# A change to a kernel

A Trainium2 kernel in Tile. Each change is traced through the code before it is run; then its result is given, and at the end why.

## The inputs

From the reference program:

~~~python
kernel_name = 'mk_decoder_preln_d4_seqx_r8_669df8'
~~~

The reference program's inputs, by name, type and shape:

~~~text
x: float32 [8, 128, 256]
ctx_1024: float32 [8, 128, 128]
fside_BxSx2_0: float32 [8, 128, 2]
mask_BxS2_bf1: bool [8, 128]
L0_attn_Wq: float32 [256, 256]
L0_attn_bq: float32 [256]
L0_attn_Wk: float32 [256, 256]
L0_attn_bk: float32 [256]
L0_attn_Wv: float32 [256, 256]
L0_attn_bv: float32 [256]
L0_attn_Wp: float32 [256, 256]
L0_attn_bp: float32 [256]
L0_xattn_Wq: float32 [256, 256]
L0_xattn_Wkv: float32 [128, 512]
L0_xattn_Wout: float32 [256, 256]
L0_xattn_bout: float32 [256]
L0_ffn_gate_w: float32 [1024, 256]
L0_ffn_gate_b: float32 [1024]
L0_ffn_val_w: float32 [1024, 256]
L0_ffn_val_b: float32 [1024]
L0_ffn_out_w: float32 [256, 1024]
L0_ffn_out_b: float32 [256]
L1_attn_W_q: float32 [256, 256]
L1_attn_W_kv: float32 [256, 256]
L1_attn_W_o: float32 [256, 256]
L1_xattn_Wq: float32 [256, 2048]
L1_xattn_Wk: float32 [128, 2048]
L1_xattn_Wv: float32 [128, 2048]
L1_xattn_Wo: float32 [2048, 256]
L1_xattn_gq: float32 [128]
L1_xattn_gk: float32 [128]
L1_ffn_w_gate: float32 [256, 8]
L1_ffn_w1: float32 [8, 256, 512]
L1_ffn_w3: float32 [8, 256, 512]
L1_ffn_w2: float32 [8, 512, 256]
L2_attn_w_qkv: float32 [256, 768]
L2_attn_w_out: float32 [256, 256]
L2_attn_decay_param: float32 [16]
L2_xattn_Wq: float32 [256, 256]
L2_xattn_bq: float32 [256]
L2_xattn_Wk: float32 [128, 256]
L2_xattn_bk: float32 [256]
L2_xattn_Wv: float32 [128, 256]
L2_xattn_bv: float32 [256]
L2_xattn_Wkv_dca: float32 [128, 512]
L2_xattn_bkv_dca: float32 [512]
L2_xattn_qn_w: float32 [16]
L2_xattn_qn_b: float32 [16]
L2_xattn_kn_w: float32 [16]
L2_xattn_kn_b: float32 [16]
L2_xattn_kn_dca_w: float32 [16]
L2_xattn_kn_dca_b: float32 [16]
L2_xattn_Wo: float32 [256, 256]
L2_xattn_bo: float32 [256]
L2_ffn_W_base: float32 [256, 256]
L2_ffn_b_base: float32 [256]
L2_ffn_A_s: float32 [256, 16]
L2_ffn_B_s: float32 [16, 256]
L2_ffn_A_r: float32 [6, 256, 16]
L2_ffn_B_r: float32 [6, 16, 256]
L2_ffn_W_router: float32 [256, 6]
L2_ffn_b_router: float32 [6]
L3_attn_W_in: float32 [256, 8512]
L3_attn_conv_w: float32 [4352, 4]
L3_attn_conv_b: float32 [4352]
L3_attn_A: float32 [64]
L3_attn_D: float32 [64]
L3_attn_dt_bias: float32 [64]
L3_attn_norm_w: float32 [4096]
L3_attn_W_out: float32 [4096, 256]
L3_xattn_Wq: float32 [256, 2048]
L3_xattn_Wk: float32 [128, 1024]
L3_xattn_Wv: float32 [128, 1024]
L3_xattn_Wo: float32 [2048, 256]
L3_ffn_down_w: float32 [256, 128]
L3_ffn_down_b: float32 [128]
L3_ffn_up_w: float32 [128, 256]
L3_ffn_up_b: float32 [256]
L3_ffn_router_w: float32 [256, 8]
L3_ffn_router_b: float32 [8]
L3_ffn_shared_w1: float32 [128, 128]
L3_ffn_shared_b1: float32 [128]
L3_ffn_shared_w2: float32 [128, 128]
L3_ffn_shared_b2: float32 [128]
L3_ffn_core_w: float32 [256, 256]
L3_ffn_core_b: float32 [256]
L3_ffn_e0_w1: float32 [128, 128]
L3_ffn_e0_b1: float32 [128]
L3_ffn_e0_w2: float32 [128, 128]
L3_ffn_e0_b2: float32 [128]
L3_ffn_e1_w1: float32 [128, 256]
L3_ffn_e1_b1: float32 [256]
L3_ffn_e1_w2: float32 [256, 128]
L3_ffn_e1_b2: float32 [128]
L3_ffn_e2_w1: float32 [128, 384]
L3_ffn_e2_b1: float32 [384]
L3_ffn_e2_w2: float32 [384, 128]
L3_ffn_e2_b2: float32 [128]
L3_ffn_e3_w1: float32 [128, 512]
L3_ffn_e3_b1: float32 [512]
L3_ffn_e3_w2: float32 [512, 128]
L3_ffn_e3_b2: float32 [128]
L3_ffn_e4_w1: float32 [128, 128]
L3_ffn_e4_b1: float32 [128]
L3_ffn_e4_w2: float32 [128, 128]
L3_ffn_e4_b2: float32 [128]
L3_ffn_e5_w1: float32 [128, 256]
L3_ffn_e5_b1: float32 [256]
L3_ffn_e5_w2: float32 [256, 128]
L3_ffn_e5_b2: float32 [128]
L3_ffn_e6_w1: float32 [128, 384]
L3_ffn_e6_b1: float32 [384]
L3_ffn_e6_w2: float32 [384, 128]
L3_ffn_e6_b2: float32 [128]
L3_ffn_e7_w1: float32 [128, 512]
L3_ffn_e7_b1: float32 [512]
L3_ffn_e7_w2: float32 [512, 128]
L3_ffn_e7_b2: float32 [128]
~~~

## The kernel

This version passes the check below. Parts that the changes do not touch are left out, as marked.

~~~python
from contextlib import ExitStack
from itertools import groupby
import concourse.bass as bass
import concourse.tile as tile
from concourse import mybir
from concourse._compat import with_exitstack
F32 = mybir.dt.float32
BF16 = mybir.dt.bfloat16
U8 = mybir.dt.uint8
U32 = mybir.dt.uint32
I32 = mybir.dt.int32
AF = mybir.ActivationFunctionType
ALU = mybir.AluOpType
AX = mybir.AxisListType
P = 128
B = 8
S = 128
D = 256
NC = D // P
T = B * S
# ... lines 21 to 27 left out
C_ID, C_LE, C_GT, C_CAUS, C_BO16, C_ONES = 0, 128, 256, 384, 512, 640
C_HM16, C_HM8, C_IOTA, C_COST, C_FREQ, C_NST = 768, 776, 792, 800, 808, 812
# ... lines 30 to 34 left out
def mm(nc, out, pairs):
    for i, (lhsT, rhs) in enumerate(pairs):
        nc.tensor.matmul(out, lhsT, rhs, start=(i == 0), stop=(i == len(pairs) - 1))
class Ctx:
# ... lines 39 to 51 left out
    def mmt(self, shape=(P, 512), dtype=F32):
        return self.psum(shape, dtype, "mm", 4)
    def trt(self, shape=(P, 4, P), dtype=F32):
        return self.psum(shape, dtype, "tr", 2)
    def ot(self, shape=(P, D)):
        return self.psum(shape, F32, "o", 2)
    def pot(self):
        return self.psum((P, 4, P), F32, "po", 1)
    def banks(self, scores=None):
# ... lines 61 to 63 left out
        self.ps = self.bank.enter_context(
            self.tc.tile_pool(name=f"ps{self.turn}", bufs=2, space=bass.MemoryType.PSUM, reuse_waits="tile")
# ... lines 66 to 68 left out
    def weights(self, pack, rows=None):
# ... lines 70 to 81 left out
    def exp_table(self, keep=True):
        ins = self.nc.scalar.preload_act_table_set("natural_log_exp_and_others")
        if keep:
            self.tc.keep_in_program_order(ins)
# ... lines 86 to 89 left out
        nc.scalar.activation(out, t, AF.Exp, scale=-0.5)
# ... lines 91 to 97 left out
    def norm(self, bias=None):
        nc, x = self.nc, self.x
        stats = self.sm.tile([P, B, 6], F32, name="ln_stats")
        mv = self.sm.tile([P, B, 2], F32, name="ln_mv")
        rstd = self.sm.tile([P, B], F32, name="ln_rstd")
        for b in range(B):
            nc.vector.bn_stats(stats[:, b, :], x[:, b, :])
            nc.vector.bn_aggr(mv[:, b, :], stats[:, b, :])
        var = self.sm.tile([P, B], F32, name="ln_var")
        nc.vector.tensor_scalar(var, mv[:, :, 1], 1e-05, None, ALU.add)
        self.exp_table()
        self.rsqrt(rstd, var)
        xn = self.xp.tile([P, B, D], F32, name="xn", bufs=1)
        xnT = self.xp.tile([P, NC, T], F32, name="xnT", bufs=1)
        for b in range(B):
            nc.vector.tensor_scalar(
                xn[:, b, :], x[:, b, :], mv[:, b, 0:1], rstd[:, b : b + 1], ALU.subtract, ALU.mult
            )
            if bias is not None:
                nc.gpsimd.tensor_tensor(x[:, b, :], x[:, b, :], bias, ALU.add)
        for g in range(2):
            for c in range(NC):
                pt = self.trt()
                for j in range(4):
                    nc.tensor.transpose(pt[:, j, :], xn[:, 4 * g + j, c * P : (c + 1) * P], self.ident)
                self.evac(xnT[:, c, g * 512 : (g + 1) * 512], pt.rearrange("p j t -> p (j t)"))
        return xn, xnT
    def add_x(self, b, y):
        self.nc.vector.tensor_tensor(self.x[:, b, :], y, self.x[:, b, :], ALU.add)
def tok(b):
    return slice(b * S, (b + 1) * S)
def scores(k, psc, q, kb):
    for r in range(4):
        rows = slice(32 * r, 32 * r + 32)
# ... lines 132 to 138 left out
        pt = k.trt()
# ... lines 140 to 142 left out
def l0_attn(k):
# ... lines 144 to 148 left out
    _, xnT = k.norm(bp)
    H, HD = 16, 16
    with k.tc.tile_pool(name="l0a", bufs=2) as wk_:
        qT = wk_.tile([P, NC, T], F32, name="qT", bufs=1)
# ... lines 153 to 160 left out
        for g in range(2):
            ts_ = slice(g * 512, (g + 1) * 512)
            for o in range(NC):
                pm = k.mmt()
                mm(nc, pm, [(wq[:, c, o * P : (o + 1) * P], xnT[:, c, ts_]) for c in range(NC)])
                nc.scalar.activation(qT[:, o, ts_], pm, AF.Identity, bias=bq[:, o : o + 1])
                pm = k.mmt()
# ... lines 168 to 174 left out
        for b in range(B):
            pv = k.ot()
            mm(nc, pv, [(xnT[:, c, tok(b)], wv[:, c, :]) for c in range(NC)])
            for o in range(NC):
                cs = slice(o * P, (o + 1) * P)
# ... lines 180 to 187 left out
        S_, PO, OS, PB, OB, PY = {}, {}, {}, {}, {}, {}
# ... lines 189 to 216 left out
        def divided(b):
            pb = PB[b].rearrange("p g (r e) -> p g r e", e=32)
            rec = k.sm.tile([P, 4, 4], F32, name="rec")
            nc.vector.reciprocal(rec, pb[:, :, :, HD])
            ob = OB[b] = wk_.tile([P, NC, 4, 2, HD], F32, name="ob")
            for o in range(NC):
                js = slice(2 * o, 2 * o + 2)
                nc.vector.tensor_tensor(
                    ob[:, o].rearrange("p r j d -> p j r d"),
                    pb[:, js, :, 0:HD],
                    rec[:, js, :].unsqueeze(3).to_broadcast([P, 2, 4, HD]),
                    ALU.mult,
                )
        def project(b):
            ov = OB[b].rearrange("p o r j d -> p (o r j d)").rearrange("p (t s) -> p s t", s=2)
            py = PY[b] = k.ot()
            mm(nc, py, [(ov[:, s_, :], wp[:, s_, :]) for s_ in range(2)])
# ... lines 234 to 252 left out
        pt = k.trt()
        for r in range(4):
            k.nc.tensor.transpose(pt[:, r, :], src(g)[:, r, :], k.ident)
        out.append(wk_.tile([P, 4, P], F32, name="pT", bufs=5))
# ... lines 257 to 267 left out
def in_step(k, n, *stages):
    with k.tc.manual_schedule():
        for t in range(n + max(lag for lag, _ in stages)):
            for lag, f in stages:
                if 0 <= t - lag < n:
                    f(t - lag)
def l0_xattn(k):
# ... lines 275 to 278 left out
    wo = w[:, 1024:1536].rearrange("p (c n) -> p c n", c=NC)
    _, xnT = k.norm(r[:, 0:256])
    H, HD = 32, 8
    with k.tc.tile_pool(name="l0x", bufs=2) as wk_, ExitStack() as inner:
# ... lines 283 to 301 left out
        qT = wk_.tile([P, NC, T], F32, name="qT", bufs=1)
# ... lines 303 to 328 left out
        for b0 in range(0, B, n):
# ... lines 330 to 339 left out
            ts_ = slice(b0 * S, (b0 + n) * S)
# ... lines 341 to 357 left out
        wk_ = inner.enter_context(k.tc.tile_pool(name="l0xa", bufs=2, reuse_waits="tile"))
        k.banks({"tr": 3, "po": 1})
        SC, PT = {}, {}
        S_, PO, OS, PB, OB, OT, PY = {}, {}, {}, {}, {}, {}, {}
# ... lines 362 to 390 left out
        def values(u):
# ... lines 392 to 395 left out
            for j, pT in enumerate(PT.pop(u)):
                for r in range(4):
                    nc.tensor.matmul(
# ... lines 399 to 403 left out
                        skip_group_check=True,
                    )
        def last(f):
            return lambda u: f(u // NC) if u % NC else None
# ... lines 408 to 411 left out
        def divided(b):
            pb = PB[b].rearrange("p j (r o e) -> p j r o e", r=4, o=NC)
            rec = k.sm.tile([P, 4, 4, NC], F32, name="rec32")
            nc.vector.reciprocal(rec, pb[:, :, :, :, HD])
            ob = OB[b] = wk_.tile([P, NC, 4, 4, HD], F32, name="ob")
            for o in range(NC):
                nc.vector.tensor_tensor(
                    ob[:, o].rearrange("p r j d -> p j r d"),
                    pb[:, :, :, o, 0:HD],
                    rec[:, :, :, o].unsqueeze(3).to_broadcast([P, 4, 4, HD]),
                    ALU.mult,
                )
# ... lines 424 to 430 left out
        def project(b):
            PY[b] = k.ot()
            mm(nc, PY[b], [(OT[b][:, c, :], wo[:, c, :]) for c in range(NC)])
# ... lines 434 to 439 left out
def l0_ffn(k):
# ... lines 441 to 444 left out
    with k.tc.tile_pool(name="l0f", bufs=2) as wk_:
# ... lines 446 to 462 left out
        wo = wb[:, 2, :].rearrange("p (c n) -> p c n", c=8)
        for _ in range(4):
# ... lines 465 to 502 left out
        for b in range(B):
            next(pieces)
            h = wk_.tile([P, FF], F32, name="h")
            for n in range(2):
                cs = slice(n * 512, (n + 1) * 512)
# ... lines 508 to 533 left out
            py = k.ot()
            mm(nc, py, [(hT[:, c, :], wo[:, c, :]) for c in range(8)])
            nc.vector.scalar_tensor_tensor(x[:, b, :], py, gh, x[:, b, :], ALU.mult, ALU.add)
def l1_attn(k):
# ... lines 538 to 541 left out
    H, HD = 16, 16
    with k.tc.tile_pool(name="l1a", bufs=2) as wk_:
# ... lines 544 to 546 left out
        for dst, l, rr in ((wqf, wqn, fwd), (wkf, wkn, fwd), (wof, invT, woT)):
            for o in range(NC):
                pm = k.ot()
                mm(nc, pm, [(l[:, c, o * P : (o + 1) * P], rr[:, c, :]) for c in range(NC)])
                k.evac(dst[:, o, :], pm)
        _, xnT = k.norm()
        G = 4
        for b0 in range(0, B, G):
            qk = []
            for wt, nm in ((wqf, "qf"), (wkf, "kf")):
                f = wk_.tile([P, G, D], F32, name=nm)
                for i in range(G):
                    pm = k.ot()
# ... lines 560 to 570 left out
            q, kv = qk
            cum = wk_.tile([P, G, D], F32, name="cum")
            for i in range(0, G, 2):
                pm = k.mmt()
# ... lines 575 to 590 left out
            for i in range(G):
                zT = wk_.tile([P, NC, P], F32, name="zT")
                turned(k, z[:, i, :], lambda g0, m: zT, NC)
                py = k.ot()
                mm(nc, py, [(zT[:, c, :], wof[:, c, :]) for c in range(NC)])
                k.add_x(b0 + i, py)
def folds(k, pool):
    nc = k.nc
    def tile_(shape, name):
        return pool.tile([P, *shape], F32, name=name, bufs=2)
# ... lines 601 to 613 left out
    for name, to, wv_at, wo_at, kv in (("p4", k.wvo1, 1536, 2048, KV_ALL), ("p10", k.wvo3, 1280, 1536, KV_HALF)):
        n = max(kv) + 1
        for hg in range(4):
# ... lines 617 to 621 left out
            for g in range(2):
                pm = k.mmt((P, 2, D))
# ... lines 624 to 629 left out
    for hg in range(4):
# ... lines 631 to 633 left out
        for c in range(NC):
            pm = k.mmt((P, 4, P))
# ... lines 636 to 641 left out
class Heads:
# ... lines 643 to 645 left out
    def bank(self, tag, shape=(P, 4, P), bufs=1):
        return self.k.ps.tile(list(shape), F32, tag=tag, name="ps_" + tag, bufs=bufs)
    def sbuf(self, name, bufs=1):
# ... lines 649 to 651 left out
        pt = self.bank("tr", bufs=2)
# ... lines 653 to 663 left out
    def output(self, u):
        k = self.k
        b, hg = divmod(u, 4)
        if hg == 0:
            self.po[b] = self.bank("o", (P, D), 2)
        uT = self.uT.pop(u)
        for j in range(4):
            k.nc.tensor.matmul(
                self.po[b], uT[:, j, :], self.wvo[:, 4 * hg + j, :], start=hg + j == 0, stop=hg + j == 6
            )
        if hg == 3:
            k.add_x(b, self.po.pop(b))
def l1_xattn(k):
# ... lines 677 to 682 left out
    with (
        k.tc.tile_pool(name="l1x", bufs=2, reuse_waits="tile") as wk_,
        k.tc.tile_pool(name="l1xw", bufs=1, reuse_waits="tile") as wp,
    ):
# ... lines 687 to 695 left out
        _, xnT = k.norm()
        k.banks()
        h = Heads(k, wk_, wvo)
        Q, K, R, QN, KN, QT, KT, SC = ({} for _ in range(8))
        def queries(u):
            b, hg = divmod(u, 4)
            Q[u] = h.bank("q")
            mm(nc, Q[u], [(xnT[:, c, tok(b)], wq[:, hg, c, :]) for c in range(NC)])
        def keys(u):
            b, hg = divmod(u, 4)
            K[u] = h.bank("k")
            mm(nc, K[u], [(k.ctxT[:, b, :], wkk[:, hg, :])])
# ... lines 708 to 738 left out
        def soften(u):
# ... lines 740 to 745 left out
            sums = k.sm.tile([P, 4], F32, name="sums")
# ... lines 747 to 771 left out
def softmax_small(k, lg, probs):
# ... lines 773 to 776 left out
    nc.vector.tensor_tensor(lg, lg, mx.unsqueeze(2).to_broadcast([P, B, n]), ALU.subtract)
    nc.scalar.activation(lg, lg, AF.Exp)
    nc.vector.tensor_reduce(mx, lg, AX.X, ALU.add)
    nc.vector.reciprocal(mx, mx)
    nc.vector.tensor_tensor(probs, lg, mx.unsqueeze(2).to_broadcast([P, B, n]), ALU.mult)
EXPERTS, CHOICES = 8, 2
BLOCKS = (CHOICES * T + EXPERTS * (P - 1)) // P
# ... lines 784 to 792 left out
def places(k, pool, hots):
    nc = k.nc
    E = EXPERTS
    def small(name, shape, dtype=F32):
        return pool.tile([P, *shape], dtype, name=name, bufs=1)
    m = small("m_to", (B, E))
    nc.vector.tensor_tensor(m, hots[0], hots[1], ALU.add)
    before = small("m_before", (B + 1, E))
# ... lines 801 to 803 left out
    pr = k.ot((P, B * E + E))
    mm(
        nc, pr[:, 0 : B * E],
        [
            (k.c[:, C_LE : C_LE + P], m.rearrange("p b e -> p (b e)")),
# ... lines 809 to 813 left out
    full = small("m_full", (8,))
    nc.vector.tensor_scalar(full, iota, float(P), None, ALU.mult)
    more = small("m_more", (E, 8))
# ... lines 817 to 822 left out
    n = small("m_n", (E,))
    nc.vector.tensor_reduce(n, more, AX.X, ALU.add)
    ends = small("m_ends", (E,))
    ones = k.ones[:, 0:E]
    nc.vector.tensor_tensor_scan(ends, ones, n, 0.0, ALU.mult, ALU.add)
    first = small("m_first", (E,))
    nc.vector.tensor_tensor(first, ends, n, ALU.subtract)
    nc.vector.tensor_scalar(first, first, float(P), -1.0, ALU.mult, ALU.add)
    at = small("m_at", (B, E))
# ... lines 832 to 837 left out
    place = small("m_place", (CHOICES, B))
    for c in range(CHOICES):
        t = small(f"m_t{c}", (B, E))
        nc.vector.tensor_tensor(t, at, hots[c], ALU.mult)
        nc.vector.tensor_reduce(place[:, c, :], t, AX.X, ALU.add)
    idx = small("m_idx", (CHOICES, B), U32)
    nc.vector.tensor_copy(idx, place)
    count = small("m_count", (BLOCKS,))
# ... lines 846 to 848 left out
    past = small("m_past", (BLOCKS, E))
# ... lines 850 to 857 left out
    whose = small("m_whose", (BLOCKS,), I32)
    nc.vector.tensor_copy(whose, count)
    return idx, whose
def l1_ffn(k):
    nc, a = k.nc, k.a
    E, I = EXPERTS, 512
    w1, w3 = k.moe_w or moe_weights(k)
    with k.tc.tile_pool(name="l1f", bufs=2, reuse_waits="tile") as wk_:
# ... lines 866 to 870 left out
        xn, xnT = k.norm()
        pl = k.ot((P, B, 8))
        for b in range(B):
            mm(nc, pl[:, b, :], [(xnT[:, c, tok(b)], wg[:, c, :]) for c in range(NC)])
# ... lines 875 to 882 left out
        for c in range(CHOICES):
            for b in range(B):
# ... lines 885 to 890 left out
                for other in sent:
                    k.tc.declare_no_dep(ins.ins, other.ins, reason="rows go to different places")
                sent.append(ins)
        k.banks()
        XT, H, HT = {}, {}, {}
        def bank(tag, shape, bufs=1):
            return k.ps.tile(list(shape), F32, tag=tag, name="ps_" + tag, bufs=bufs)
        def fetch(i):
# ... lines 899 to 901 left out
            for c in range(NC):
                nc.tensor.transpose(pt[:, c, :], xs[:, c * P : (c + 1) * P], k.ident)
# ... lines 904 to 906 left out
        def up(i):
            at = WH[i] = nc.tensor.value_load(whose[0:1, i : i + 1], min_val=0, max_val=(E - 1) * 1024)
            xT = XT.pop(i)
# ... lines 910 to 917 left out
        def turn(i):
            pt = bank("t", (P, 4, P))
            h = H.pop(i)
            for c in range(4):
                nc.tensor.transpose(pt[:, c, :], h[:, c, :], k.ident)
            HT[i] = wk_.tile([P, 4, P], F32, name="hT")
            nc.scalar.copy(HT[i], pt)
        def down(i):
            at = WH.pop(i)
            hT = HT.pop(i)
            py = bank("y", (P, D))
            mm(nc, py, [(hT[:, c, :], w2[:, bass.ds(at + c * D, D)]) for c in range(4)])
            y = wk_.tile([P, D], F32, name="y")
            nc.vector.tensor_copy(y, py)
            nc.sync.dma_start(k.rows_out[i * P : (i + 1) * P, :], y)
        in_step(k, BLOCKS, (2, turn), (1, up), (0, fetch), (2, down))
        for b in range(B):
            for c in range(CHOICES):
                yg = wk_.tile([P, D], F32, name="yg", bufs=8)
                nc.gpsimd.indirect_dma_start(
                    out=yg,
                    out_offset=None,
                    in_=k.rows_out,
                    in_offset=bass.IndirectOffsetOnAxis(ap=idx[:, c, b : b + 1], axis=0),
                )
                nc.vector.scalar_tensor_tensor(
                    k.x[:, b, :], yg, top[:, b, c : c + 1], k.x[:, b, :], ALU.mult, ALU.add
                )
def l2_attn(k):
    nc, a = k.nc, k.a
    w = k.weights(a["p6"])
# ... lines 949 to 1000 stand in the diff
    wq = w[:, 0:512].rearrange("p (c n) -> p c n", c=NC)
    wm, wd = w[:, 512:1024], w[:, 1024:1536]
    wo = w[:, 1536:2048].rearrange("p (c n) -> p c n", c=NC)
    bkv = w[:, 2048:2560]
    knw, knb = w[:, 2560:2576], w[:, 2576:2592]
    bq, bo, qnw, qnb = r[:, 0:256], r[:, 256:512], r[:, 512:528], r[:, 528:544]
    _, xnT = k.norm(bo)
    H, HD, G = 16, 16, 4
    with k.tc.tile_pool(name="l2x", bufs=2) as wk_, ExitStack() as inner:
        pr = inner.enter_context(k.tc.tile_pool(name="l2xp", bufs=2))
        cm = pr.tile([P, B, S], F32, name="cm", bufs=1)
        cd = pr.tile([P, B, S], F32, name="cd", bufs=1)
        nc.gpsimd.memset(cm, 0.0)
        nc.gpsimd.memset(cd, 0.0)
        nc.gpsimd.tensor_copy(cm[:, :, 0:SM], k.ctxT[:, :, 0:SM])
        nc.gpsimd.tensor_copy(cd[:, :, SM:S], k.ctxT[:, :, SM:S])
        def ln(t, wt, bt):
            n = t.shape[1]
            m = k.sm.tile([P, n], F32, name="hm")
            v = k.sm.tile([P, n], F32, name="hv")
            sq = pr.tile([P, n, HD], F32, name="hsq")
            nc.vector.tensor_reduce(m, t, AX.X, ALU.add)
            nc.vector.tensor_scalar(m, m, 1.0 / HD, None, ALU.mult)
            nc.vector.tensor_tensor(t, t, m.unsqueeze(2).to_broadcast([P, n, HD]), ALU.subtract)
            nc.scalar.activation(sq, t, AF.Square)
            nc.vector.tensor_reduce(v, sq, AX.X, ALU.add)
            nc.scalar.activation(v, v, AF.Sqrt, scale=1.0 / HD, bias=k.eps6)
            nc.vector.reciprocal(v, v)
# ... lines 1029 to 1031 left out
        qT = wk_.tile([P, NC, T], F32, name="qT", bufs=1)
        kb = wk_.tile([P, NC, 2, T], F32, name="kb", bufs=1)
        va = wk_.tile([P, B, H, 2, 32], F32, name="va", bufs=1)
        nc.gpsimd.memset(va, 0.0)
        sides = (k.c[:, C_LE + SM - 1 : C_LE + SM], k.c[:, C_GT + SM - 1 : C_GT + SM])
        for t, side in enumerate(sides):
# ... lines 1038 to 1040 left out
        for b0 in range(0, B, G):
            qs = pr.tile([P, G, D], F32, name="qs")
            ks = pr.tile([P, G, D], F32, name="ks")
            for i in range(G):
                b = b0 + i
                pq = k.ot()
                mm(nc, pq, [(xnT[:, c, tok(b)], wq[:, c, :]) for c in range(NC)])
                nc.vector.tensor_tensor(qs[:, i, :], pq, bq, ALU.add)
                pk = k.mmt((P, H, 2, HD))
# ... lines 1050 to 1056 left out
                for t, side in enumerate(sides):
# ... lines 1058 to 1060 left out
            ts_ = slice(b0 * S, (b0 + G) * S)
            for src, isk in ((qs, False), (ks, True)):
                for c in range(NC):
                    pt = k.trt()
                    for i in range(G):
                        nc.tensor.transpose(pt[:, i, :], src[:, i, c * P : (c + 1) * P], k.ident)
                    pf = pt.rearrange("p j t -> p (j t)")
                    if not isk:
                        k.evac(qT[:, c, ts_], pf)
                        continue
                    nc.scalar.activation(kb[:, c, 0, ts_], pf, AF.Copy, scale=k.m16[:, 0:1])
                    nc.vector.tensor_scalar(kb[:, c, 1, ts_], pf, k.m16[:, 1:2], None, ALU.mult)
        inner.close()
        wk_ = inner.enter_context(k.tc.tile_pool(name="l2xa", bufs=2, reuse_waits="tile"))
        parts = ((0, SM), (SM, S))
        k.banks({"tr": 2, "po": 2})
        SC, PT = {}, {}
        S_, PO, OS, OB, OT, PY = {}, {}, {}, {}, {}, {}
        act, dve = nc.scalar.copy, nc.vector.tensor_copy
        def score(b):
            psc = SC[b] = k.sct()
            for o in range(NC):
                scores(k, lambda r, n: psc[:, r, o * 256 : o * 256 + n], qT[:, o, tok(b)], kb[:, o, :, tok(b)])
            s = S_[b] = wk_.tile([P, 4, 4, P], F32, name="s", bufs=3)
            act(s.rearrange("p r g t -> p (r g t)"), psc.rearrange("p r n -> p (r n)"))
        def less_max(b):
            sv = S_[b].rearrange("p r g t -> p (r g) t")
            mx = k.sm.tile([P, 2, H], F32, name="mx2")
            sc = SC.pop(b).rearrange("p r (g t) -> p (r g) t", t=P)
            for n, (u, e) in enumerate(parts):
                nc.vector.tensor_reduce(mx[:, n, :], sc[:, :, u:e], AX.X, ALU.max)
                nc.gpsimd.tensor_tensor(
                    sv[:, :, u:e], sv[:, :, u:e], mx[:, n, :].unsqueeze(2).to_broadcast([P, H, e - u]), ALU.subtract
                )
        def exp(b):
            sf = S_[b].rearrange("p r g t -> p (r g t)")
            nc.scalar.activation(sf, sf, AF.Exp, scale=HD**-0.5)
        def turn_p(b):
            PT[b] = all_turned(k, wk_, lambda g: S_[b][:, :, g, :], [dve, dve, act, act])
        def values(b):
            PO[b] = [k.pot(), k.pot()]
            for g, pT in enumerate(PT.pop(b)):
# ... lines 1103 to 1113 left out
        def divided(b):
            ob = OB[b] = wk_.tile([P, NC, 2, 2, 2, HD], F32, name="ob")
            for u in range(2):
                pb = back_turned(k, OS[b][u]).rearrange("p g (c t e) -> p (g c) t e", c=2, t=2)
                rec = k.sm.tile([P, 8, 2], F32, name="rec")
                nc.vector.reciprocal(rec, pb[:, :, :, HD])
                w2 = wk_.tile([P, 8, 2, HD], F32, name="w2")
                nc.vector.tensor_tensor(
                    w2, pb[:, :, :, 0:HD], rec.unsqueeze(3).to_broadcast([P, 8, 2, HD]), ALU.mult
                )
                wv = w2.rearrange("p (o j c) t d -> p o j c t d", o=NC, j=2)
                for o in range(NC):
                    nc.gpsimd.tensor_tensor(
                        ob[:, o, u].rearrange("p c j d -> p j c d"), wv[:, o, :, :, 0, :], wv[:, o, :, :, 1, :], ALU.add
                    )
        def turn_out(b):
            OT[b] = wk_.tile([P, NC, P], F32, name="oT")
            pt = k.ot((P, NC, P))
            obf = OB[b].rearrange("p o u c j d -> p o (u c j d)")
            for o in range(NC):
                nc.tensor.transpose(pt[:, o, :], obf[:, o, :], k.ident)
            dve(OT[b], pt)
        def project(b):
            PY[b] = k.ot()
            mm(nc, PY[b], [(OT[b][:, c, :], wo[:, c, :]) for c in range(NC)])
        in_step(
            k, B,
            (4, turn_out), (0, score), (2, turn_p), (0, less_max), (2, values), (4, project),
            (4, lambda b: k.add_x(b, PY[b])), (3, divided), (1, exp), (2, copied),
        )
def l2_ffn(k):
    nc, a = k.nc, k.a
    E, R = 6, 16
# ... lines 1147 to 1154 left out
    _, xnT = k.norm(bb)
    pl = k.ot((P, B, E))
    for b in range(B):
        mm(nc, pl[:, b, :], [(xnT[:, c, tok(b)], wr[:, c, :]) for c in range(NC)])
# ... lines 1159 to 1163 left out
    _, hots = top2(k, probs)
# ... lines 1165 to 1168 left out
    with k.tc.tile_pool(name="l2f", bufs=2) as wk_:
        for b in range(B):
            pu = k.ot((P, 1 + E, R))
            mm(nc, pu, [(xnT[:, c, tok(b)], wa[:, c, :]) for c in range(NC)])
# ... lines 1173 to 1179 left out
            pt = k.trt((N, P))
            nc.tensor.transpose(pt, hw, k.ident)
            hT = wk_.tile([N, P], F32, name="hT")
            k.evac(hT, pt)
            py = k.ot()
            mm(nc, py, [(xnT[:, c, tok(b)], wb[:, c, :]) for c in range(NC)] + [(hT, wB)])
            k.add_x(b, py)
def l3_attn(k):
    nc, a = k.nc, k.a
    H, HD, DI = 64, 64, 4096
    parts = k.tc.dram_tile([3, H, B, S], BF16, name="parts")
    K = 3 + 3 * 2 * B
    with (
        k.tc.tile_pool(name="l3a", bufs=1, reuse_waits="tile") as wk_,
        k.tc.tile_pool(name="l3aw", bufs=1, reuse_waits="tile") as wp,
    ):
        def tile_(shape, name, bufs=1, pool=wk_):
            return pool.tile([P, *shape], F32, name=name, bufs=bufs)
        XZ, WO = {}, {}
        def load(p):
            XZ[p] = tile_([2, NC, 2 * P], "wxz", 3, wp)
            WO[p] = tile_([2, D], "wo", 4, wp)
# ... lines 1202 to 1220 left out
        _, xnT = k.norm()
# ... lines 1222 to 1225 left out
        own = wk_.tile([K, H // 2, S], BF16, name="own")
# ... lines 1227 to 1233 left out
        dt_ = tile_([B, H], "dt")
        k.banks({})
        def bank(tag, bufs=2):
            return k.ps.tile([P, 512], F32, tag=tag, name="ps_" + tag, bufs=bufs)
        XC, ZS, EE, DTX, YG, PO = {}, {}, {}, {}, {}, {}
        PAD = {}
        def project(n, wt, at, g):
            xp = PAD[n] if n in PAD else pads[n % 2]
            pm = bank("xz")
            mm(nc, pm, [(wt[:, c, at], xnT[:, c, g * 512 : (g + 1) * 512]) for c in range(NC)])
            nc.scalar.copy(xp[:, 4 * g : 4 * g + 4, 3:], pm.rearrange("p (b s) -> p b s", s=S))
# ... lines 1245 to 1259 left out
        def sums(n):
            nc.sync.dma_start(
                upto[n % 2][0:3].rearrange("p k s -> p (k s)"),
                parts[:, 2 * n : 2 * n + 2].rearrange("q h b s -> q (h b s)"),
            )
        def decay(n, i):
# ... lines 1266 to 1268 left out
            pm = bank("xz")
# ... lines 1270 to 1278 left out
        def weigh(n):
            nc.vector.tensor_tensor(EE[n], EE[n], gT.unsqueeze(1).to_broadcast([P, 2, B, S]), ALU.mult)
# ... lines 1281 to 1293 left out
        PY = {}
        def scan(n):
            dtx, ee = DTX.pop(n), EE.pop(n)
            for g in range(2):
                py = PY[n, g] = bank("ty")
                for i in range(4):
                    for h in range(2):
                        mm(
                            nc, py[h * HD : (h + 1) * HD, i * S : (i + 1) * S],
                            [(dtx[:, 4 * g + i, h, :], ee[:, h, 4 * g + i, :])],
                        )
        def skip(n):
            YG[n] = tile_([T], "yg", 4)
            xc = XC.pop(n).rearrange("p b s -> p (b s)")
            for g in range(2):
                ts_ = slice(g * 512, (g + 1) * 512)
# ... lines 1310 to 1312 left out
        def gate(n, g):
# ... lines 1314 to 1316 left out
            ts_ = slice(g * 512, (g + 1) * 512)
# ... lines 1318 to 1322 left out
        def weighted(n):
            wo = WO[n // 2][:, n % 2, :]
# ... lines 1325 to 1335 left out
        def output(some, b):
            for n in some:
                nc.tensor.matmul(
                    PO[b // 2][:, b % 2 * D : (b % 2 + 1) * D], YG[n][:, tok(b)], WO[n // 2][:, n % 2, :],
                    start=False, stop=n == 31 and b % 2 == 1,
                )
        with k.tc.manual_schedule():
# ... lines 1343 to 1369 left out
            cs = ze.rearrange("p i b h -> p (i b h)")[:, 0:512]
# ... lines 1371 to 1484 left out
            for b in range(B):
                output((30, 31), b)
            pr = bank("ty")
            for b in range(B):
                mm(nc, pr[:, b : b + 1], [(ssq[:, tok(b)], k.ones[:, 0:1])])
            ms, rms = (k.sm.tile([P, B], F32, name=n) for n in ("ms", "rms"))
            nc.vector.tensor_scalar(ms, pr[:, 0:B], 1.0 / DI, 1e-05, ALU.mult, ALU.add)
            k.exp_table(False)
# ... lines 1493 to 1498 left out
def l3_xattn(k):
    nc = k.nc
    HD = 128
    wk_ = k.l3x
# ... lines 1503 to 1507 left out
    _, xnT = k.norm()
    k.banks()
    h = Heads(k, wk_, wvo)
    TT, SC, SUM = {}, {}, {}
    def queries(u):
        b, hg = divmod(u, 4)
        pq = h.bank("q", bufs=2)
        for j in range(4):
            mm(nc, pq[:, j, :], [(wqk[:, c, 4 * hg + j, :], xnT[:, c, tok(b)]) for c in range(NC)])
        TT[u] = h.sbuf("tT", 2)
        nc.scalar.copy(TT[u], pq)
    def score(u):
        b = u // 4
        psc = h.bank("sc")
        t = TT.pop(u)
# ... lines 1523 to 1528 left out
        nc.gpsimd.tensor_tensor(s, s, mx.unsqueeze(2).to_broadcast([P, 4, P]), ALU.subtract)
    def soften(u):
        s = h.p[u]
        nc.scalar.activation(s, s, AF.Exp, scale=HD**-0.5)
        sums = k.sm.tile([P, 4], F32, name="sums")
        nc.vector.tensor_reduce(sums, s, AX.X, ALU.add)
        nc.vector.reciprocal(sums, sums)
        nc.vector.tensor_scalar(sums, sums, anyk[:, u // 4 : u // 4 + 1], None, ALU.mult)
        nc.gpsimd.tensor_tensor(s, s, sums.unsqueeze(2).to_broadcast([P, 4, P]), ALU.mult)
    in_step(
        k, 4 * B,
        (2, soften), (0, queries), (3, h.turn_p), (1, score), (3, h.mix), (4, h.output),
    )
def l3_ffn(k):
# ... lines 1543 to 1547 left out
    core = w[:, 768:1280].rearrange("p (c n) -> p c n", c=NC)
# ... lines 1549 to 1557 left out
    _, xnT = k.norm()
# ... lines 1559 to 1561 left out
    pl = k.ot((P, B, 8))
    for b in range(B):
        mm(nc, pl[:, b, :], [(xnT[:, c, tok(b)], rw[:, c, :]) for c in range(NC)])
    lb = k.sm.tile([P, 8], F32, name="lb")
    nc.vector.tensor_tensor(lb, rb, k.c[:, C_COST : C_COST + 8], ALU.subtract)
# ... lines 1567 to 1573 left out
    nc.vector.tensor_tensor(gs, top[:, :, 1], top[:, :, 0], ALU.subtract)
    nc.scalar.activation(g[:, 1, :], gs, AF.Exp)
    nc.vector.tensor_scalar(gs, g[:, 1, :], 1.0, None, ALU.add)
    nc.vector.reciprocal(g[:, 0, :], gs)
# ... lines 1578 to 1584 left out
    nc.vector.tensor_tensor(rest, gs.unsqueeze(2).to_broadcast([P, B, 8]), wt, ALU.subtract)
    gall = k.sm.tile([P, B, 8], F32, name="gall")
    nc.vector.tensor_copy(gall, gs.unsqueeze(2).to_broadcast([P, B, 8]))
    with k.tc.tile_pool(name="l3f", bufs=2) as wk_:
# ... lines 1589 to 1593 left out
        for e, h in enumerate(HID):
# ... lines 1595 to 1597 left out
        pc = k.ot((8, P))
# ... lines 1599 to 1601 left out
        gh = wk_.tile([P, T], F32, name="gh", bufs=1)
        gx = wk_.tile([P, NC, T], F32, name="gx", bufs=1)
        for h in range(2):
            ts_ = slice(h * 512, (h + 1) * 512)
            ph = k.mmt()
            mm(nc, ph, [(dw[:, c, :], xnT[:, c, ts_]) for c in range(NC)])
            nc.scalar.activation(gh[:, ts_], ph, AF.Gelu, bias=db)
        for c in range(NC):
            nc.scalar.activation(gx[:, c, :], xnT[:, c, :], AF.Gelu)
        acc = wk_.tile([P, B, P], F32, name="acc", bufs=1)
        sh = wk_.tile([P, T], F32, name="sh", bufs=1)
        for h in range(2):
            ts_ = slice(h * 512, (h + 1) * 512)
            ph = k.mmt()
            mm(nc, ph, [(sw1, gh[:, ts_])])
            nc.scalar.activation(sh[:, ts_], ph, AF.Gelu, bias=sb1)
        for b in range(B):
            pt = k.trt((8, 2, P))
            nc.tensor.transpose(pt[:, 0, :], rest[:, b, :], k.ident)
            nc.tensor.transpose(pt[:, 1, :], gall[:, b, :], k.ident)
            wT = wk_.tile([8, 2, P], F32, name="wT")
            k.evac(wT, pt)
            ps = k.ot((P, P))
            mm(nc, ps, [(sh[:, tok(b)], sw2)])
            nc.vector.tensor_tensor(acc[:, b, :], ps, sb2, ALU.add)
            pz = k.ot((P, P))
# ... lines 1628 to 1630 left out
        for e, hid in enumerate(HID):
            n = hid // P
            for h in range(2):
                ts_ = slice(h * 512, (h + 1) * 512)
                u = wk_.tile([P, 4, 512], F32, name="u")
                for c in range(n):
                    pu = k.mmt()
                    mm(nc, pu, [(w1[:, c0 + c, :], gh[:, ts_])])
                    nc.scalar.activation(u[:, c, :], pu, AF.Gelu, bias=b1[:, c0 + c : c0 + c + 1])
                for i in range(4):
                    b = 4 * h + i
                    py = k.ot((P, P))
                    mm(nc, py, [(u[:, c, tok(i)], w2[:, c0 + c, :]) for c in range(n)])
                    nc.vector.scalar_tensor_tensor(
                        acc[:, b, :], py, wt[:, b, e : e + 1], acc[:, b, :], ALU.mult, ALU.add
                    )
            c0 += n
        for b in range(B):
            pt = k.trt((P, P))
            nc.tensor.transpose(pt, acc[:, b, :], k.ident)
            oT = wk_.tile([P, P], F32, name="oT")
            k.evac(oT, pt)
            py = k.ot()
            mm(nc, py, [(gx[:, c, tok(b)], core[:, c, :]) for c in range(NC)] + [(oT, up)])
            k.add_x(b, py)
LAYERS = [
    l0_attn, l0_xattn, l0_ffn,
    l1_attn, l1_xattn, l1_ffn,
    l2_attn, l2_xattn, l2_ffn,
    l3_attn, l3_xattn, l3_ffn,
]
@with_exitstack
def decoder(ctx: ExitStack, tc: tile.TileContext, a, out):
    nc = tc.nc
    k = Ctx(nc, tc, a)
    const = ctx.enter_context(tc.tile_pool(name="const", bufs=1))
    k.xp = ctx.enter_context(tc.tile_pool(name="xp", bufs=1))
    k.sm = ctx.enter_context(tc.tile_pool(name="sm", bufs=2))
    k.c = const.tile([P, C_N], F32, name="consts")
    nc.sync.dma_start(k.c, a["consts"])
    k.x = const.tile([P, B, D], F32, name="x")
    for g in range(2):
        nc.scalar.dma_start(k.x[:, 4 * g : 4 * g + 4, :], a["x"][4 * g : 4 * g + 4].rearrange("b s d -> s b d"))
    k.ident = k.c[:, C_ID : C_ID + P]
# ... lines 1675 to 1684 stand in the diff
        n = m.shape[1]
        nc.vector.tensor_reduce(m, k.c[:, at : at + 4 * n].rearrange("p (r j) -> p j r", j=n), AX.X, ALU.add)
    k.bank = ctx.enter_context(ExitStack())
    k.banks()
    k.ctxT = const.tile([P, B, S], F32, name="ctxT")
    k.cx = const.tile([P, B, P], F32, name="cx")
    nc.scalar.dma_start(k.cx, a["ctx_1024"].rearrange("b s d -> s b d"))
    turned(k, k.cx.rearrange("p b d -> p (b d)"), lambda g, m: k.ctxT[:, g : g + m, :], B)
    k.rows_in = tc.dram_tile([BLOCKS * P, D], F32, name="rows_in")
    k.rows_out = tc.dram_tile([BLOCKS * P, D], F32, name="rows_out")
    zero = const.tile([P, D], F32, name="zero_rows")
    nc.gpsimd.memset(zero, 0.0)
    k.zero_b = const.tile([P, P], BF16, name="zero_b")
    nc.gpsimd.memset(k.zero_b, 0.0)
    k.less_own = tc.dram_tile([2 * B, 2 * B, S], BF16, name="less_own")
    with tc.tile_pool(name="start", bufs=1) as start:
        rows = start.tile([2 * B, 2 * B, S], BF16, name="less_own_rows")
        nc.gpsimd.tensor_scalar(
            rows, k.c[0 : 2 * B, C_ID : C_ID + 2 * B].unsqueeze(2).to_broadcast([2 * B, 2 * B, S]), -1.0, None, ALU.mult
        )
        nc.gpsimd.dma_start(k.less_own, rows)
    nc.gpsimd.dma_start(
        k.rows_in.rearrange("(n p) d -> p n d", p=P), zero.unsqueeze(1).to_broadcast([P, BLOCKS, D])
    )
    k.mb = const.tile([P, B, S], F32, name="mb")
    k.anyk = const.tile([P, B], F32, name="anyk")
    k.wvo1, k.wvo3 = (tc.dram_tile([P, 16, D], F32, name=n) for n in ("wvo1", "wvo3"))
    k.wqk3 = tc.dram_tile([P, NC, 16, P], F32, name="wqk3")
    with tc.tile_pool(name="mask", bufs=1) as start:
        mu = start.tile([P, B, S], U8, name="mu")
# ... lines 1715 to 1719 left out
        nc.vector.tensor_scalar(k.mb, k.mb, 1.0, -NEG, ALU.subtract, ALU.mult)
    if l0_ffn not in LAYERS:
        with tc.tile_pool(name="folds", bufs=2) as pool:
            for _ in folds(k, pool):
# ... lines 1724 to 1726 left out
    for home, some in groupby(LAYERS, lambda f: homes.get(f, "wp0")):
        with ExitStack() as pools:
            if home == "wp2":
                k.l3x = pools.enter_context(tc.tile_pool(name="l3x", bufs=2, reuse_waits="tile"))
            if home:
                bufs = 1 if home == "moe" else 2
                pool = pools.enter_context(tc.tile_pool(name=home, bufs=bufs, reuse_waits="tile"))
# ... lines 1734 to 1742 left out
def _arrays(i):
    import numpy as np
    f32 = np.float32
    def rows(m):
# ... lines 1747 to 1752 left out
    def cols(v):
        return v.reshape(-1, P).T
    a = {n: i[n] for n in ("x", "ctx_1024", "fside_BxSx2_0")}
    a["mask_BxS2_bf1"] = np.ascontiguousarray(i["mask_BxS2_bf1"]).view(np.uint8)
    at = np.arange(P)
    c = np.zeros((P, C_N), f32)
    c[:, C_ID : C_ID + P] = np.eye(P)
    c[:, C_LE : C_LE + P] = at[:, None] <= at[None, :]
    c[:, C_GT : C_GT + P] = at[:, None] > at[None, :]
    c[:, C_CAUS : C_CAUS + P] = np.where(at[None, :] <= at[:, None], 0.0, NEG)
    c[:, C_BO16 : C_BO16 + P] = at[:, None] // 16 == at[None, :] // 16
    c[:, C_ONES : C_ONES + P] = 1.0
    c[:, C_HM16 : C_HM16 + 8] = at[:, None] // 16 == np.arange(8)
# ... lines 1766 to 1769 left out
    c[:, C_NST : C_NST + S] = at != 0
# ... lines 1771 to 1773 left out
    a["p0"] = pack(*(rows(p(n).T) for n in ("Wq", "Wk", "Wv", "Wp")), cols(p("bq")), cols(p("bk")))
# ... lines 1775 to 1777 left out
    a["p1"] = pack(rows(p("Wq")), rows(p("Wkv")), rows(p("Wout")))
# ... lines 1779 to 1781 left out
    a["p2"] = np.stack([rows(p(n).T) for n in ("gate_w", "val_w", "out_w")])
# ... lines 1783 to 1793 left out
    a["p3"] = pack(
        rows(p("W_q")), rows(p("W_kv")), rows(p("W_o").T),
        rows(np.kron(eye, fwd).astype(f32)), rows(np.kron(eye, inv).astype(f32)),
# ... lines 1797 to 1800 left out
    a["p4"] = np.stack(
        [
            pack(
                rows(p("Wq")[:, h : h + 512]), p("Wk")[:, h : h + 512], p("Wv")[:, h : h + 512],
                rows(p("Wo")[h : h + 512]),
# ... lines 1806 to 1811 left out
    a["p5g"] = np.ascontiguousarray(rows(p("w_gate")))
    a["p5"] = np.stack([pack(rows(p("w1")[e]), rows(p("w3")[e]), rows(p("w2")[e])) for e in range(8)])
    def p(n):
        return i["L2_attn_" + n]
    a["p6"] = pack(rows(p("w_qkv")), rows(p("w_out")), cols(np.repeat(p("decay_param"), 16)))
# ... lines 1817 to 1821 left out
    def two(main, last):
        return np.concatenate(
            [np.broadcast_to(main, (SM, main.size)), np.broadcast_to(last, (DCA, last.size))]
        )
    a["p7"] = pack(
        rows(p("Wq")), p("Wk"), p("Wv"), wd, rows(p("Wo")), two(bm, bd),
# ... lines 1828 to 1833 left out
    a["p8"] = pack(
        rows(p("W_base")), rows(np.concatenate([p("A_s"), ar], 1)),
        below(np.concatenate([p("B_s"), p("B_r").reshape(96, D)])), rows(p("W_router")),
# ... lines 1837 to 1841 left out
    a["p9"] = pack(
        rows(wi[:, 8192:]), p("conv_w").reshape(34, P, 4).transpose(1, 0, 2).reshape(P, -1),
# ... lines 1844 to 1846 left out
    a["p9s"] = np.stack(
        [
            pack(
                rows(wi[:, 4096 + h : 4096 + h + 512]), rows(wi[:, h : h + 512]), rows(p("W_out")[h : h + 512])
# ... lines 1851 to 1856 left out
    a["p10"] = np.stack(
        [
            pack(
                rows(p("Wq")[:, 512 * h : 512 * h + 512]), p("Wk")[:, 256 * h : 256 * h + 256],
                p("Wv")[:, 256 * h : 256 * h + 256], rows(p("Wo")[512 * h : 512 * h + 512]),
# ... lines 1862 to 1868 left out
    a["p11"] = pack(
        rows(p("down_w")), p("up_w"), p("shared_w1"), p("shared_w2"), rows(p("core_w")),
        rows(p("router_w")),
# ... lines 1872 to 1892 left out
~~~

## The check

Each version is built for the chip and then run in the instruction-level simulator with its race detector on. The run must end, and the outputs must be finite and agree with the reference within bounds. A version can fail by a data race, a semaphore race, a deadlock, NaN or inf, wrong values, a read of memory that it has not written, or a refusal by the build. The simulator fills memory that was never written with NaN and refuses most reads of bytes that still belong to an earlier tile. Tile gives a tile its slot at its first write; tiles of one tag take their slots in the order in which the code first writes them, while other ready work may be reordered; a deadlock over slots is found when the kernel is built. The race detector takes semaphore waits and drains, with what follows from them, as order. Queue order serves between TensorE's matmuls and transposes, except in the row-tile case below; on another engine it does not order a compute instruction's write after an earlier compute instruction's read, whatever the distance. It also counts as data races, when nothing orders them, two engines on one PSUM bank and 32-partition quadrant, reads included; two matmuls from different row tiles of one tiling mode into one bank and quadrant; and two Pool instructions in which different Q7 cores both read or both write the same 16 partitions, the cores being counted from each operand's start partition. A wait on an engine's compute instruction covers its earlier compute instructions. Most reads of SBUF or PSUM bytes last written under another tensor's name are refused, padding included.

## Change 1, to the kernel above

~~~diff
--- before.py
+++ after.py
@@ -949,52 +949,109 @@
     wqkv = w[:, 0:1536].rearrange("p (c n) -> p c n", c=NC)
     wo = w[:, 1536:2048].rearrange("p (c n) -> p c n", c=NC)
     dp = w[:, 2048:2050]
-    _, xnT = k.norm()
-    with k.tc.tile_pool(name="l2a", bufs=2) as wk_:
+    HALF = 4 * S
+    with k.tc.tile_pool(name="l2a", bufs=2, reuse_waits="tile") as wk_:
         dec = k.sm.tile([P, 2], F32, name="dec")
+        k.exp_table()
         nc.scalar.activation(dec, dp, AF.Exp, scale=-1.0)
         nc.vector.tensor_scalar(dec, dec, 1.0, None, ALU.add)
         nc.vector.reciprocal(dec, dec)
-        dt_ = wk_.tile([P, NC, B, S], F32, name="dect", bufs=1)
-        nst = k.c[:, C_NST : C_NST + S].unsqueeze(1).to_broadcast([P, B, S])
+        dt_ = wk_.tile([P, NC, 4, S], F32, name="dect", bufs=1)
+        nst = k.c[:, C_NST : C_NST + S].unsqueeze(1).to_broadcast([P, 4, S])
         for o in range(NC):
             nc.vector.tensor_scalar(dt_[:, o, :, :], nst, dec[:, o : o + 1], None, ALU.mult)
-        qT = wk_.tile([P, NC, T], F32, name="qT", bufs=1)
-        kT = wk_.tile([P, NC, T], F32, name="kT", bufs=1)
-        kvT = wk_.tile([P, NC, T], F32, name="kvT", bufs=1)
+        heads = wk_.tile([P, NC, 4, 32], F32, name="heads", bufs=1)
+        feats = wk_.tile([P, NC, 4, P], F32, name="feats", bufs=1)
+        nc.gpsimd.memset(heads, 0.0)
         for o in range(NC):
-            for g in range(2):
-                ts_ = slice(g * 512, (g + 1) * 512)
-                for n, dst in ((0, qT), (1, kT), (2, kvT)):
-                    pm = k.mmt()
-                    cs = slice(n * D + o * P, n * D + (o + 1) * P)
-                    mm(nc, pm, [(wqkv[:, c, cs], xnT[:, c, ts_]) for c in range(NC)])
-                    if n < 2:
-                        t = wk_.tile([P, 512], F32, name="t")
-                        nc.vector.tensor_scalar(t, pm, 0.0, None, ALU.min)
-                        nc.scalar.activation(t, t, AF.Exp)
-                        nc.vector.scalar_tensor_tensor(dst[:, o, ts_], pm, 0.0, t, ALU.max, ALU.add)
-                    else:
-                        nc.vector.tensor_tensor(dst[:, o, ts_], pm, kT[:, o, ts_], ALU.mult)
-            rkv = wk_.tile([P, T], F32, name="rkv")
-            rks = wk_.tile([P, T], F32, name="rks")
-            dd = dt_[:, o, :, :].rearrange("p b s -> p (b s)")
-            nc.vector.tensor_tensor_scan(rkv, dd, kvT[:, o, :], 0.0, ALU.mult, ALU.add)
-            nc.vector.tensor_tensor_scan(rks, dd, kT[:, o, :], 0.0, ALU.mult, ALU.add)
-            nc.gpsimd.tensor_tensor(rks, rks, qT[:, o, :], ALU.mult)
-            nc.gpsimd.tensor_tensor(rkv, rkv, qT[:, o, :], ALU.mult)
-            for g in range(2):
-                ts_ = slice(g * 512, (g + 1) * 512)
-                pd = k.mmt()
-                mm(nc, pd, [(k.c[:, C_BO16 : C_BO16 + P], rks[:, ts_])])
-                den = wk_.tile([P, 512], F32, name="den")
-                nc.vector.tensor_scalar(den, pd, 1e-06, None, ALU.max)
-                nc.vector.reciprocal(den, den)
-                nc.vector.tensor_tensor(qT[:, o, ts_], rkv[:, ts_], den, ALU.mult)
-        for b in range(B):
-            py = k.ot()
-            mm(nc, py, [(qT[:, c, tok(b)], wo[:, c, :]) for c in range(NC)])
-            k.add_x(b, py)
+            nc.gpsimd.tensor_copy(
+                heads[:, o, :, 8 * o : 8 * o + 8],
+                k.c[:, C_HM16 : C_HM16 + 8].unsqueeze(1).to_broadcast([P, 4, 8]),
+            )
+        pt = k.trt((P, NC, P))
+        for o in range(NC):
+            nc.tensor.transpose(pt[:, o, :], heads[:, o].rearrange("p j h -> p (j h)"), k.ident)
+        until = k.c[:, C_LE : C_LE + P].rearrange("p (j t) -> p j t", t=32)[:, :, 31]
+        own = k.sm.tile([P, 4], F32, name="own4")
+        nc.vector.tensor_copy(own, until)
+        nc.vector.tensor_tensor(own[:, 1:4], own[:, 1:4], until[:, 0:3], ALU.subtract)
+        for o in range(NC):
+            nc.vector.tensor_tensor(
+                feats[:, o], pt[:, o, :].unsqueeze(1).to_broadcast([P, 4, P]), own.unsqueeze(2).to_broadcast([P, 4, P]),
+                ALU.mult,
+            )
+        _, xnT = k.norm()
+        K, V, Q, Z, RKV, DEN, REC, PB, PY = ({} for _ in range(9))
+        def tile_(name, bufs=2):
+            return wk_.tile([P, HALF], F32, name=name, bufs=bufs)
+        def project(s, n, to):
+            g, o = divmod(s, NC)
+            to[s] = k.mmt()
+            cs = slice(n * D + o * P, n * D + (o + 1) * P)
+            mm(nc, to[s], [(wqkv[:, c, cs], xnT[:, c, g * HALF : (g + 1) * HALF]) for c in range(NC)])
+        def elu(s, of, name):
+            z = of[s]
+            e, z1 = tile_("e"), tile_("z1")
+            nc.scalar.activation(e, z, AF.Exp)
+            nc.scalar.activation(z1, z, AF.Identity, bias=k.one)
+            of[s] = tile_(name)
+            return lambda: nc.vector.scalar_tensor_tensor(of[s], e, 1.0, z1, ALU.min, ALU.max)
+        def keys(s):
+            Z[s] = elu(s, K, "k")
+        def queries(s):
+            Z[s] = elu(s, Q, "q")
+        def scan(s):
+            dd = dt_[:, s % NC].rearrange("p b s -> p (b s)")
+            kv, rkv, rks = tile_("kv", 1), tile_("rkv", 4), tile_("rks")
+            Z.pop(s)()
+            nc.vector.tensor_tensor(kv, V.pop(s), K[s], ALU.mult)
+            nc.vector.tensor_tensor_scan(rks, dd, K.pop(s), 0.0, ALU.mult, ALU.add)
+            nc.vector.tensor_tensor_scan(rkv, dd, kv, 0.0, ALU.mult, ALU.add)
+            RKV[s] = rkv, rks
+        def weigh(s):
+            rkv, rks = RKV[s]
+            Z.pop(s)()
+            nc.vector.tensor_tensor(rks, rks, Q[s], ALU.mult)
+            nc.vector.tensor_tensor(rkv, rkv, Q.pop(s), ALU.mult)
+        def sums(s):
+            g, o = divmod(s, NC)
+            rks = RKV[s][1]
+            if o == 0:
+                DEN[g] = k.trt((P, P))
+            for j in range(4):
+                nc.tensor.matmul(
+                    DEN[g][32 * j : 32 * j + 32, :], heads[:, o, j, :], rks[:, tok(j)],
+                    start=o == 0, stop=o == 1, skip_group_check=True,
+                )
+        def inverse(g):
+            r = REC[g] = wk_.tile([P, P], F32, name="rec")
+            nc.vector.tensor_scalar(r, DEN.pop(g), 1e-06, None, ALU.max)
+            nc.vector.reciprocal(r, r)
+        def spread(g):
+            r = REC.pop(g)
+            for o in range(NC):
+                PB[g, o] = k.mmt()
+                for j in range(4):
+                    nc.tensor.matmul(PB[g, o][:, tok(j)], feats[:, o, j, :], r, start=True, stop=True)
+        def divided(g):
+            for o in range(NC):
+                rkv = RKV[2 * g + o][0]
+                nc.vector.tensor_tensor(rkv, rkv, PB.pop((g, o)), ALU.mult)
+        def output(g):
+            for j in range(4):
+                b = 4 * g + j
+                PY[b] = k.ot()
+                mm(nc, PY[b], [(RKV[2 * g + o][0][:, tok(j)], wo[:, o, :]) for o in range(NC)])
+                k.add_x(b, PY.pop(b))
+        def last(f):
+            return lambda s: f(s // NC) if s % NC else None
+        in_step(
+            k, NC * 2,
+            (0, lambda s: project(s, 1, K)), (0, keys), (0, lambda s: project(s, 2, V)),
+            (1, sums), (1, last(inverse)), (0, scan),
+            (0, lambda s: project(s, 0, Q)), (1, last(spread)), (0, queries), (1, last(divided)),
+            (0, weigh), (1, last(output)),
+        )
 def l2_xattn(k):
     nc, a = k.nc, k.a
     w, r = k.weights(a["p7"], a["r7"])
@@ -1675,10 +1732,10 @@
     k.ones = k.c[:, C_ONES : C_ONES + P]
     k.ident_b = const.tile([P, P], BF16, name="ident_b")
     nc.vector.tensor_copy(k.ident_b, k.ident)
-    small = const.tile([P, 3], F32, name="small")
-    for i, value in enumerate((1e-05, 1e-06, 1.5707963267948966)):
+    small = const.tile([P, 4], F32, name="small")
+    for i, value in enumerate((1e-05, 1e-06, 1.5707963267948966, 1.0)):
         nc.gpsimd.memset(small[:, i : i + 1], value)
-    k.eps5, k.eps6, k.half_pi = (small[:, i : i + 1] for i in range(3))
+    k.eps5, k.eps6, k.half_pi, k.one = (small[:, i : i + 1] for i in range(4))
     masks = const.tile([P, 6], F32, name="masks")
     k.m16, k.m8 = masks[:, 0:2], masks[:, 2:6]
     for m, at in ((k.m16, C_HM16), (k.m8, C_HM8)):
~~~

### Trace

1. Hunks in order.
- Hunk 1a: `k.norm()` moves below a new set-up; pool `l2a` gains `reuse_waits="tile"`; `k.exp_table()` is added; `dect` shrinks to [P, 2, 4, 128].
- Hunk 1b: `qT/kT/kvT` go; new `heads` [P,2,4,32], `feats` [P,2,4,128], `own4` [P,4], one "tr" tile `pt`.
- Hunk 1c: stages run under `in_step` with n = 4; PSUM tags "mm" (4 bufs), "tr" (2), "o" (2); SBUF tags e, z1, k, q, rks, rec (2), kv (1), rkv (4).
- Hunk 2: `small` grows to 4 columns; `k.one` = column 3, memset to 1.0.

2. Constants. `heads` is zeroed, then `heads[:, o, :, 8*o:8*o+8]` takes `c[p, C_HM16+h] = (p//16 == h)`. Both Pool instructions start at partition 0, so each core touches its own 16 partitions. Columns reach 15 of 32. The transpose gives `pt[32j+h', o, p] = heads[p,o,j,h']`, shape 128×128. `until[p, j] = (p <= 32j+31)`; subtracting `until[:, 0:3]` from `own[:, 1:4]` leaves `own[p,j] = (p//32 == j)`: p=40 gives until 0,1,1,1, own 0,1,0,0. So `feats[32j'+h', o, j, f] = (j'==j)·(h' == 8o + f//16)`. That product has one PSUM input, `pt`. All bytes of `feats` are written before `spread`.

3. Feature map. Old: exp(min(z,0)) + max(z,0). New: max(min(exp z, 1), z+1). For z=2: min = 1, max = 3; old 1+2 = 3. For z=−1: 0.368 against 0, gives 0.368, as before. For z=−3: 0.0498 against −2. Does `Exp` overflow? Only above z≈88; z is a projection of layer-normed rows; the weight scale is not printed. Both readers of `z` are on ScalarE, so K and Q banks have one reading engine; V is read by VectorE alone.

4. Dictionary flow. At step t, `keys` stores Z[t]; `scan` pops it and runs the closure, which writes `of[s]` = the new "k" tile (K[s] was rebound from the PSUM tile after both activations were traced). `V.pop(s)`, `K.pop(s)` follow. `queries` sets Z[t] again, `weigh` pops it. `last(f)` fires for s=1 (g=0) and s=3 (g=1), at t=2 and t=4. RKV[0], RKV[1] exist at t=2; RKV[2], RKV[3] at t=4. No missing key.

5. Scan. `dd` is 512 columns, with `nst` zero at position 0 of each batch (`at != 0`), so the state resets per batch; half g holds batches 4g..4g+3, and s%2 = o matches `cs`. Shapes [P,512] agree.

6. `sums`: does a `start=True` clear another open group's bits? Four groups j share one bank at partitions 32j..32j+31, M=32, K=128, N=128. The Trainium skill, PSUM — Partial Sum Buffer, states that a first matmul clears bits over the bank only in the quadrants it writes, and that groups in different quadrants are independent. Each j owns its quadrant. o=0 runs at t=1, o=1 at t=2 (t=3, 4 for g=1); matmuls between them target "mm" and "o" tiles, separate banks. All four use operands starting at partition 0, one row tile, so column tiles only. DEN[32j+h', token] = denominator of head h' for batch j: rows 0–7 get o=0's sum plus zeros, rows 8–15 zeros plus o=1's sum, rows 16–31 zero. An output starting at partition 96 is a legal column position by the Trainium skill, TensorE: Matmul & The Clock Gate, which lists 0/32/64/96.

7. `inverse` and `spread`. All 128 partitions of DEN are written. Zero rows become 1e-06, reciprocal 1e6, finite; `feats` is zero on those rows, so they contribute 0. `PB[g,o][f, tok(j)] = Σ feats[row,o,j,f]·r[row,token]` selects row 32j+8o+f//16: the reciprocal of the right head and batch. Four `start=True, stop=True` matmuls write disjoint 128-column slices of one bank; later starts clear bits but not data, and nothing accumulates. `divided` multiplies `rkv` (already times q) with one PSUM input. `output` contracts features over o=0,1 with `wo[:, o, :]`, as the removed loop did.

8. "mm" slots (4). t=0: K0, V0, Q0; K0 is released after `keys`, V0 after `scan`, Q0 after `queries`. t=1 is the same. t=2 in traced order: K2 (read by keys), V2, scan reads V2, Q2, PB00, PB01, queries reads Q2, divided reads PB. Under a free pool at most Q2, PB00, PB01 are live. Under strict rotation allocation numbers are K2=6, V2=7, Q2=8, PB00=9, PB01=10; number 10 needs number 6, read already; number 9 needs Q1, read at t=1. t=3: K3=11, V3=12 needs Q2, read at t=2; Q3=13 needs PB00, divided at t=2. t=4: PB10=14, PB11=15 need 10 and 11. Every slot's readers precede its next writer in trace order.

9. "tr" slots (2): `pt`, four in `norm`, DEN0, DEN1. `pt` is released by `feats`, which depends on nothing later. DEN0 ends at t=2, DEN1 starts at t=3. "o": each PY is read by `add_x` at once. Banks: 4+2+2 = 8, the same three tags the removed code and `norm` used. Which pool `k.ps` is here is set in lines left out.

10. SBUF slots. e, z1 (2): keys t and queries t each take one; keys' pair is read in `scan`, queries' in `weigh`, both in the same t. "k", "q" end inside their step; kv (1) ends in its `scan`. rks (2): rks_s is written at t=s, last read by `sums(s)` at t=s+1; rks2 at t=2 needs rks0, read at t=1. `sums(t−1)` depends on `weigh(t−1)`, earlier. rkv (4): four tiles, four slots, no reuse. No cycle forms between PE, ACT and DVE since every wait points backward in the manual order.

11. Ordering. Tile generates the waits; no `declare_no_dep` is added. In-place VectorE updates of rks, rkv, r are tracked per tile. `add_x` writes `x[:, b]` after `norm`'s reads, which `xnT` and hence PY depend on. Removed blocks carried no manual waits. Space: about 17 tiles of 2 KiB plus 4+4+1+1 KiB, some 44 KiB, against about 52 KiB before, a decrease. Exp and Identity need no separate set: the Trainium skill, ScalarE: Activation LUTs, places identity in every set. `k.one` is written in `decoder` before any layer.

12. Weighing. No certain fault appears: the arithmetic matches the old, slots close, banks have single readers. The riskiest new access is the four-quadrant accumulation into `DEN[g]` held open across a step, opened by `DEN[g][32 * j : 32 * j + 32, :]` with `start=o == 0` per quadrant. Residual risk lies in a build refusal of that form or of the schedule. The version should pass.

Verdict before the run: it passes the check (chance of passing: 80 in 100).

### Result

The version passed the check. It also gave the right result on a Trainium2 chip.

## Why change 1 passed

A near version failed with a data race:

~~~text
PsumBankConflict: PSUM bank conflict (core 0): PE WRITE(ps_mm_7218) and the earlier PE WRITE(ps_mm_7218) both use PSUM bank 5, partitions 0-31, and nothing orders them: the earlier instruction is PE instruction #2973 and engine PE is only synchronized with PE instructions through #2970. PSUM collision: two Tensor Engine matmuls from different row tiles (stationary operands at SBUF partitions 0 and 32, tiling mode 32x128) write the same PSUM bank quadrant (partitions 0-127 and 0-127) without ordering. The PE array runs different row tiles of one tiling mode concurrently; on trn2 this is NRT error 1004 (PSUM_COLLISION) at 4 or more fp32 columns per matmul and silently wrong sums at 1-2 columns [cut]
~~~

From that version to this one:

~~~diff
--- before.py
+++ after.py
@@ -962,5 +962,5 @@
             nc.vector.tensor_scalar(dt_[:, o, :, :], nst, dec[:, o : o + 1], None, ALU.mult)
         heads = wk_.tile([P, NC, 4, 32], F32, name="heads", bufs=1)
-        feats = wk_.tile([P, NC, P], F32, name="feats", bufs=1)
+        feats = wk_.tile([P, NC, 4, P], F32, name="feats", bufs=1)
         nc.gpsimd.memset(heads, 0.0)
         for o in range(NC):
@@ -972,5 +972,13 @@
         for o in range(NC):
             nc.tensor.transpose(pt[:, o, :], heads[:, o].rearrange("p j h -> p (j h)"), k.ident)
-        nc.vector.tensor_copy(feats, pt)
+        until = k.c[:, C_LE : C_LE + P].rearrange("p (j t) -> p j t", t=32)[:, :, 31]
+        own = k.sm.tile([P, 4], F32, name="own4")
+        nc.vector.tensor_copy(own, until)
+        nc.vector.tensor_tensor(own[:, 1:4], own[:, 1:4], until[:, 0:3], ALU.subtract)
+        for o in range(NC):
+            nc.vector.tensor_tensor(
+                feats[:, o], pt[:, o, :].unsqueeze(1).to_broadcast([P, 4, P]), own.unsqueeze(2).to_broadcast([P, 4, P]),
+                ALU.mult,
+            )
         _, xnT = k.norm()
         K, V, Q, Z, RKV, DEN, REC, PB, PY = ({} for _ in range(9))
@@ -1025,6 +1033,5 @@
                 PB[g, o] = k.mmt()
                 for j in range(4):
-                    rows = slice(32 * j, 32 * j + 32)
-                    nc.tensor.matmul(PB[g, o][:, tok(j)], feats[rows, o, :], r[rows], start=True, stop=True)
+                    nc.tensor.matmul(PB[g, o][:, tok(j)], feats[:, o, j, :], r, start=True, stop=True)
         def divided(g):
             for o in range(NC):
~~~

The most fragile place is `spread`, where four matmuls fill the slices `tok(j)` of one "mm" tile, a single PSUM bank, each over partitions 0-127.

The near version fed them `feats[rows, o, :]` and `r[rows]` with `rows = slice(32 * j, 32 * j + 32)`, so each j was a different 32-row tile. The message names two writers of `ps_mm_7218` in bank 5 with stationary operands at partitions 0 and 32, which are j=0 and j=1. The deciding rule stands in the message and in the Trainium skill, PSUM — Partial Sum Buffer: different row tiles of one tiling mode may not write one bank and quadrant without ordering, and on trn2 this gives error 1004 at 4 or more fp32 columns per matmul. Disjoint columns do not help, and queue order does not cover it.

The passing line is `nc.tensor.matmul(PB[g, o][:, tok(j)], feats[:, o, j, :], r, start=True, stop=True)`. Both operands span 128 partitions from 0, so there is one row tile and queue order holds. The batch choice moves into the data: `own[p, j]` is 1 only where p//32 == j, so `feats[:, o, j, :]` is zero outside rows 32j to 32j+31. The rows of `r` it discards are finite, at most 1e6 after the `1e-06` max, and add 0. The chip run confirms the values.

The trace in hindsight. Steps 2 and 7 decided the values, and step 6 the `DEN[g]` accumulation. Step 7 cleared `spread` on bits and columns only; it never stated that full-partition operands remove the row-tile conflict, and step 12 ranked `DEN[g]` riskiest instead.

Step 12's "banks have single readers" holds for every PSUM tile the change adds; it is not shown for the "tr" tiles in `norm`, which go through `evac`, whose engines are not printed. Step 11 is false in "about 52 KiB before": dect 8, qT/kT/kvT 24, t 4, rkv 8, rks 8, den 4 make 56 KiB. It also overcounts the new side: e, z1, k, q and rks at 2 slots each, kv at 1 and rkv at 4 are 15 tiles of 2 KiB, not 17, so the total is 40 KiB, not 44. Step 6 is false in naming "o" tiles: in traced order only `project` matmuls into "mm" tiles stand between the o=0 and o=1 halves of `sums`. Step 2 says "Both Pool instructions", but there are three, one memset and two copies, all starting at partition 0.

Step 9's pool and step 3's weight scale rested on unprinted lines. The result settles the doubt about a build refusal and the output at partition 96.

To carry over. When several matmuls write column slices of one PSUM tile, check the start partition and row count of their SBUF operands: 32-row slices at different starts are separate row tiles and, in one tiling mode and when nothing orders them, collide in a shared bank and quadrant. Full 128-partition operands with a zero mask keep one row tile, provided the masked rows are finite.
